# A change to a kernel

A Trainium2 kernel in raw Bass. Each change is traced through the code before it is run; then its result is given, and at the end why.

## The inputs

The reference program's inputs, by name, type and shape:

~~~text
x: float32 [128, 32, 256]
itok_B_1_198: int32 [128]
itok_Bx257_0_4111: int32 [128, 257]
itok_B_37_3939: int32 [128]
L0_cond_weights: float32 [200, 32, 32]
L1_cond_Wq: float32 [256, 256]
L1_cond_Wk: float32 [128, 256]
L1_cond_Wv: float32 [128, 256]
L1_cond_Wo: float32 [256, 256]
L1_cond_q_norm_scale: float32 [32]
L1_cond_k_norm_scale: float32 [32]
L1_cond_k_blocks: float32 [4112, 4, 16, 32]
L1_cond_v_blocks: float32 [4112, 4, 16, 32]
~~~

## The kernel

This version passes the check below. Parts that the changes do not touch are left out, as marked.

~~~python
import numpy as np
import concourse.bass as bass
from concourse import mybir
from contextlib import ExitStack
F32 = mybir.dt.float32
I32 = mybir.dt.int32
ALU = mybir.AluOpType
ACT = mybir.ActivationFunctionType
AX = mybir.AxisListType
P = 128
B, T, D = 128, 32, 256
H, G, HD = 8, 4, 32
H2 = H // G
HALF = HD // 2
BLOCK, WINDOW = 16, 128
NBLK = 257
CACHE = 16 * NBLK
CONDS = 200
EPS = 1e-6
THETA = 10000.0
SCALE = 256.0 ** (-0.5)
BW = G * BLOCK * HD
TOK = G * HD
TPS = P // T
NT = B // TPS
NG = NT // 2
SLOTS = 11
PADDED = 16
BACK = WINDOW // BLOCK
WR = 3
KEYS = SLOTS * BLOCK
CH = KEYS // 2
NW = WR * B
SKIP = 65536.0
BIG = float(2.0 ** 100)
HUGE = 3.0e38
TWO_PI_A, TWO_PI_B = 6.28125, 0.0019350051879882812
TWO_PI_C = float(2 * np.pi - TWO_PI_A - TWO_PI_B)
ROUND = float(1.5 * 2 ** 23)
PI_IN = 3.1415925
def constants():
# ... lines 42 to 44 left out
    row = lambda a: np.tile(np.asarray(a, np.float64).reshape(1, -1), (P, 1))
# ... lines 46 to 70 left out
def build(nc, at, x, cond, table, kv_lens, l0_w, wq, wk, wv, wo, q_scale, k_scale, k_blocks, v_blocks, consts, out):
    with ExitStack() as ctx:
        def sb(name, cols, dt=F32):
            return ctx.enter_context(nc.sbuf_tensor(name, [P, cols], dt))
        def sem(name):
            return ctx.enter_context(nc.semaphore(name))
        l0_rows = nc.dram_tensor("l0_rows", (B, T * HD), F32, kind="Internal").ap()
        new_kv = nc.dram_tensor("new_kv", (B * T, 2 * TOK), F32, kind="Internal").ap()
        upd = [nc.dram_tensor(n, (NW, BW), F32, kind="Internal").ap() for n in ("updated_k", "updated_v")]
        X = sb("x_res", NT * D)
        Q = sb("q_rows", NT * D)
        CST = sb("consts", consts.shape[1])
        WO_T = sb("wo_t", H2 * D)
        RSTD_Q = sb("rstd_q", NT * H)
        small = sb("small", 520)
        ints = sb("ints", 120, I32)
        ARENA = sb("arena", 31744)
        def c(name, a=0, b=None):
            s, n = at[name]
            return CST[:, s + a:s + (n if b is None else b)]
# ... lines 91 to 93 left out
        def cut(n):
            s = used[0]
            used[0] += n
            return small[:, s:s + n]
# ... lines 98 to 107 left out
        def icut(n):
            s = n_cols[0]
            n_cols[0] += n
            return ints[:, s:s + n]
# ... lines 112 to 114 left out
        def region(s, n):
            return ARENA[:, s:s + n]
        BASE = [[region(4096 * j + 2048 * kv, BW) for kv in range(2)] for j in range(WR)]
        W_RAW = region(0, 1536).rearrange("p (o d) -> p o d", d=D)
        TBL_I = ARENA[:, 1536:1536 + NBLK].bitcast(I32)
        TBL = region(1536 + NBLK, NBLK)
        ANG = [region(2050 + 512 * i, NT * HALF) for i in range(3)]
        EQ = region(3586, WR * NW)
        JUNK = region(4738, NW)
        ROWS = region(5122, 512)
        CAND = region(5634, WR * BLOCK * B).rearrange("p (o j b) -> p o j b", j=WR, b=B)
        DIAG = region(11778, 512)
        MATCHES = region(5634, SLOTS * NW)
        LHS = [region(5634 + 4224 + P * i, P) for i in range(2)]
        R0 = 12288
        MERGE = [region(R0 + 4096 * j, BLOCK * 2 * TOK) for j in range(WR)]
        ROW = region(R0, NT * 2 * TOK).rearrange("p (j c) -> p j c", c=2 * TOK)
        A1 = R0 + 8192
        L0_W = region(A1, NT * HD).rearrange("p (j d) -> p j d", d=HD)
        W_DIAG = [region(A1 + 1024 + P * i, P) for i in range(2)]
        W_QKV = region(A1 + 1280, 2 * 512).rearrange("p (c n) -> p c n", c=2)
        X1S = [region(A1 + 2304 + D * i, D) for i in range(2)]
        X1T = [region(A1 + 2816 + D * i, D) for i in range(2)]
        SQ, TA, TB = (region(24576 + 1024 * i, 1024) for i in range(3))
        TABS = [region(27648 + 1024 * i, NT * HD).rearrange("p (j d) -> p j d", d=HD) for i in range(4)]
        COS_Q, SIN_Q, COS_K, SIN_K = TABS
        KG = [region(2048 * i, BW) for i in range(2)]
        VG = [region(4096 + 2048 * i, BW) for i in range(2)]
        KT = [region(8192 + 2048 * i, BW) for i in range(2)]
        VT = [region(12288 + 2048 * i, BW) for i in range(2)]
        PR = [region(16384 + H * KEYS * i, H * KEYS).rearrange("p (h k) -> p h k", k=KEYS) for i in range(2)]
        PT = [region(19200 + 2048 * i, 2048) for i in range(2)]
        VR = [region(23296 + 1024 * i, 1024) for i in range(2)]
        QD = [region(25344 + 1024 * i, 1024).rearrange("p (h n) -> p h n", n=P) for i in range(2)]
        AT = [region(27392 + D * i, D) for i in range(2)]
        RB = region(27904, D)
        Y = [region(28160 + D * i, D) for i in range(2)]
        R32 = [region(28672 + D * i, D) for i in range(2)]
        QS = [region(29184 + D * i, D) for i in range(2)]
        MASK = [region(29696 + KEYS * i, KEYS) for i in range(2)]
        LOWER = region(30048, KEYS)
        NMAX = [region(30224 + H * i, H) for i in range(2)]
        SUMS = [region(30240 + H * i, H) for i in range(2)]
        PS = [ctx.enter_context(nc.psum_tensor(f"bank{i}", [P, 512], F32)) for i in range(8)]
        consts_in, ints_in, w_in, gain_in, l0_got, l0_kept, l0_in = (sem(n) for n in (
            "consts_in", "ints_in", "w_in", "gain_in", "l0_got", "l0_kept", "l0_in"))
        x_in, cond_in = sem("x_in"), sem("cond_in")
        dve_step, pool_step, act_step = sem("dve_step"), sem("pool_step"), sem("act_step")
# ... lines 163 to 166 left out
        turned, kept_w, angles, sines, cosines, gains, tables = (sem(n) for n in (
            "turned", "kept_w", "angles", "sines", "cosines", "gains", "tables"))
# ... lines 169 to 178 left out
        k_in = [sem(f"k_in{i}") for i in range(2)]
        v_in = [sem(f"v_in{i}") for i in range(2)]
        kt_set, vt_set, q_scaled, qd_set, mask_set = (sem(n) for n in (
            "kt_set", "vt_set", "q_scaled", "qd_set", "mask_set"))
        scored, masked, probs, p_turned, p_kept, v_turned, v_kept = (sem(n) for n in (
            "scored", "masked", "probs", "p_turned", "p_kept", "v_turned", "v_kept"))
        r_set, r_spread, r_kept, summed_o, o_scaled, y_done, y_set = (sem(n) for n in (
            "r_set", "r_spread", "r_kept", "summed_o", "o_scaled", "y_done", "y_set"))
        y_sent = [sem(f"y_sent{i}") for i in range(2)]
        KC, KN = 4, NT // 4
        QC, QN = 8, NT // 8
        block = ctx.enter_context(nc.Block())
        @block.sync
        def _(sp):
            sp.dma_start(kv_i, kv_lens.rearrange("(b o) -> b o", o=1)).then_inc(ints_in, 16)
            sp.dma_start(TBL_I, table).then_inc(ints_in, 16)
            sp.dma_start(CST[:, :], consts).then_inc(consts_in, 16)
            sp.dma_start(W_RAW[:, 0:2, :], wq.rearrange("(o p) d -> p o d", p=P)).then_inc(w_in, 16)
            sp.dma_start(W_RAW[:, 2, :], wk).then_inc(w_in, 16)
            sp.dma_start(W_RAW[:, 3, :], wv).then_inc(w_in, 16)
            for o in range(2):
                for e in range(H2):
                    sp.dma_start(W_RAW[:, 4 + o, P * e:P * (e + 1)].rearrange("p (g d) -> p g d", d=HD),
                                 wo[P * o:P * (o + 1), :].rearrange("p (g e d) -> p e g d", e=H2, d=HD)[:, e]).then_inc(w_in, 16)
            sp.dma_start(qk_gain[:, 0:HD], q_scale.rearrange("(o d) -> o d", o=1).to_broadcast([P, HD])).then_inc(gain_in, 16)
            sp.dma_start(qk_gain[:, 2 * HD:3 * HD], k_scale.rearrange("(o d) -> o d", o=1).to_broadcast([P, HD])).then_inc(gain_in, 16)
            sp.wait_ge(l0_got, 16)
            sp.dma_start(l0_rows, Q[:, 0:T * HD]).then_inc(l0_kept, 16)
            x_tiles = x.rearrange("(j s) c t -> (s c) j t", s=TPS)
            for n in range(2):
                sp.dma_start(x3[:, 16 * n:16 * n + 16, :], x_tiles[:, 16 * n:16 * n + 16, :]).then_inc(x_in, 16)
            sp.wait_ge(l0_kept, 16)
            sp.dma_start(L0_W, l0_rows.rearrange("(j s) (c d) -> (s c) j d", s=TPS, d=HD)).then_inc(l0_in, 16)
            for n in range(KC):
                sp.wait_ge(k_roped, n + 1)
                sp.dma_start(new_kv.rearrange("(j p) c -> p j c", p=P)[:, KN * n:KN * (n + 1), :],
                             ROW[:, KN * n:KN * (n + 1), :]).then_inc(kv_stored, 16)
            for j in range(WR):
                sp.wait_ge(merged_k, j + 1)
                sp.dma_start(upd[0][P * j:P * (j + 1), :], BASE[j][0]).then_inc(upd_stored, 16)
                sp.wait_ge(merged_v, j + 1)
                sp.dma_start(upd[1][P * j:P * (j + 1), :], BASE[j][1]).then_inc(upd_stored, 16)
            out_tiles = out.rearrange("(j s) c t -> j (s c) t", s=TPS)
            with sp.Fori(0, NG) as g:
                for b2 in range(2):
                    sp.wait_ge(y_set, 2 * g + b2 + 1)
                    sp.dma_start(out_tiles[bass.ds(2 * g + b2, 1)].rearrange("o p t -> p (o t)"),
                                 Y[b2]).then_inc(y_sent[b2], 16)
            for b2 in range(2):
                sp.wait_ge(y_sent[b2], 16 * NG)
        @block.gpsimd
        def _(pool):
            steps = [0]
            def link(ins):
                steps[0] += 1
                ins.then_inc(pool_step, 1)
                pool.wait_ge(pool_step, steps[0])
# ... lines 236 to 244 left out
            def w_diag(j, slot):
                pool.tensor_tensor(W_DIAG[slot].rearrange("p (s d) -> p s d", s=TPS),
                                   L0_W[:, bass.ds(j, 1), :].to_broadcast([P, TPS, HD]),
                                   c("same_quadrant").rearrange("p (s d) -> p s d", s=TPS),
                                   ALU.mult).then_inc(w_diag_set, 1)
# ... lines 250 to 291 left out
            for j in range(WR):
                for kv, cache in enumerate((k_blocks, v_blocks)):
                    pool.indirect_dma_start(BASE[j][kv], None, cache.rearrange("n g o d -> n (g o d)"),
                                            bass.IndirectOffsetOnAxis(base_idx[:, j:j + 1], 0),
                                            bounds_check=CACHE - 1, oob_is_err=False).then_inc(base_in[j], 16)
            pool.wait_ge(kv_stored, 16 * KC)
            for j in range(WR):
                pool.wait_ge(laid_k, j + 1)
                pool.wait_ge(laid_v, j + 1)
                for o in range(BLOCK):
                    pool.indirect_dma_start(MERGE[j][:, 2 * TOK * o:2 * TOK * (o + 1)], None, new_kv,
                                            bass.IndirectOffsetOnAxis(win_idx[:, BLOCK * j + o:BLOCK * j + o + 1], 0),
                                            bounds_check=B * T - 1, oob_is_err=False).then_inc(won_in[j], 16)
            pool.wait_ge(upd_stored, 16 * 2 * WR)
            for i in range(2):
                pool.memset(KG[i], 0.0).then_inc(cleared, 1)
                pool.memset(VG[i], 0.0).then_inc(cleared, 1)
            pool.wait_ge(cleared, 4)
            def gather(g):
                for buf, got, cache in ((KG, k_in, k_blocks), (VG, v_in, v_blocks)):
                    pool.indirect_dma_start(buf[g % 2], None, cache.rearrange("n g o d -> n (g o d)"),
                                            bass.IndirectOffsetOnAxis(idx_cache[:, g:g + 1], 0),
                                            bounds_check=CACHE - 1, oob_is_err=False).then_inc(got[g % 2], 16)
                for buf, got, new in ((KG, k_in, upd[0]), (VG, v_in, upd[1])):
                    pool.wait_ge(got[g % 2], 32 * (g // 2) + 16)
                    pool.indirect_dma_start(buf[g % 2], None, new,
                                            bass.IndirectOffsetOnAxis(idx_upd[:, g:g + 1], 0),
                                            bounds_check=NW - 1, oob_is_err=False).then_inc(got[g % 2], 16)
            gather(0)
            gather(1)
            pool.wait_ge(q_rstd, QC)
            for n in range(NT):
                if n >= 2:
                    pool.wait_ge(qd_set, n - 1)
                pool.tensor_tensor(QS[n % 2].rearrange("p (h d) -> p h d", d=HD),
                                   q3[:, n, :].rearrange("p (h d) -> p h d", d=HD),
                                   RSTD_Q[:, H * n:H * (n + 1)].unsqueeze(2).to_broadcast([P, H, HD]),
                                   ALU.mult).then_inc(q_scaled, 1)
                if n % 2 == 1 and n // 2 + 2 < NG:
                    pool.wait_ge(kt_set, n // 2 + 1)
                    pool.wait_ge(vt_set, n // 2 + 1)
                    gather(n // 2 + 2)
        @block.vector
        def _(dve):
            steps = [0]
            def link(ins):
                steps[0] += 1
                ins.then_inc(dve_step, 1)
                dve.wait_ge(dve_step, steps[0])
            dve.wait_ge(ints_in, 32)
# ... lines 342 to 358 left out
            for j in range(WR):
                dve.tensor_scalar(DIAG[:, B * j:B * (j + 1)], c("ident"), blk[:, BACK + j:BACK + j + 1], None,
                                  ALU.mult).then_inc(diag_set, 1)
            dve.tensor_scalar(DIAG[:, NW:NW + B], c("ident"), r_f, None, ALU.mult).then_inc(diag_set, 1)
            dve.tensor_copy(base_idx, blk[:, BACK:BACK + WR]).then_inc(base_set, 1)
            dve.wait_ge(spread_ps, 1)
# ... lines 365 to 449 left out
            with dve.Fori(0, QC) as n:
# ... lines 451 to 454 left out
                dve.wait_ge(q_squared, n + 1)
                dve.tensor_reduce(ss, SQ.rearrange("p (h d) -> p h d", d=HD), AX.X, ALU.add).then_inc(q_summed, 1)
                dve.tensor_tensor(ta, qt, COS_Q[:, tiles, :].unsqueeze(2).to_broadcast(wide), ALU.mult).then_inc(dve_step, 1)
                for half in range(2):
                    dve.tensor_tensor(tb[:, :, :, HALF * half:HALF * (half + 1)],
# ... lines 460 to 462 left out
                dve.wait_ge(dve_step, base + 4 * n + 3)
                dve.tensor_tensor(qt, ta, tb, ALU.add).then_inc(dve_step, 1)
                dve.wait_ge(q_root, n + 1)
                dve.reciprocal(RSTD_Q[:, bass.ds(QN * H * n, QN * H)], sd).then_inc(q_rstd, 1)
                dve.wait_ge(dve_step, base + 4 * n + 4)
            steps[0] = base + 4 * QC
# ... lines 469 to 473 left out
            dve.wait_ge(upd_stored, 16 * 2 * WR)
            for b2 in range(2):
                link(dve.memset(QD[b2], 0.0))
            def by_key(buf):
                return buf.rearrange("p (g k o) -> p g o k", g=G, o=BLOCK)
            def turn_k(g, p):
                dve.wait_ge(k_in[p], 16 * (g - p) + 32)
                dve.transpose(by_key(KT[p]), KG[p].rearrange("p (g o d) -> p g o d", g=G, d=HD)).then_inc(kt_set, 1)
            def turn_v(g, p):
                dve.wait_ge(v_in[p], 16 * (g - p) + 32)
                dve.transpose(by_key(VT[p]), VG[p].rearrange("p (g o d) -> p g o d", g=G, d=HD)).then_inc(vt_set, 1)
            unit = dve.alloc_register("units_scored")
            dve.reg_mov(unit, 0)
            def spread_q(n, b2):
                dve.wait_ge(q_scaled, n + 1)
                for rg in range(TPS):
                    ins = dve.transpose(QD[b2][T * rg:T * (rg + 1), :, T * rg:T * (rg + 1)],
                                        QS[b2][T * rg:T * (rg + 1), :].rearrange("p (h d) -> p h d", d=HD))
                ins.then_inc(qd_set, 1)
            def mask(n, b2):
                dve.tensor_scalar(LOWER, c("neg_dist"), lo[:, bass.ds(n, 1)], 0.0, ALU.add, ALU.max).then_inc(mask_set, 1)
                dve.wait_ge(mask_set, 2 * n + 1)
                dve.scalar_tensor_tensor(MASK[b2], c("dist"), hi[:, bass.ds(n, 1)], LOWER, ALU.subtract, ALU.max).then_inc(mask_set, 1)
            def lower(n, b2, g):
                dve.wait_ge(mask_set, 2 * n + 2)
                dve.reg_add(unit, unit, 1)
                dve.wait_ge(upd_stored, 16 * 2 * WR)
                dve.wait_ge(scored, unit)
                for h2 in range(H2):
                    h = H2 * g + h2
                    dve.tensor_tensor_reduce(out=PR[b2][:, h, :], in0=PS[g % 2][:, KEYS * h2:KEYS * (h2 + 1)],
                                             in1=MASK[b2], scale=1.0, scalar=HUGE, op0=ALU.add, op1=ALU.min,
                                             accum_out=NMAX[b2][:, h:h + 1]).then_inc(masked, 1)
            def invert(n, b2):
                dve.wait_ge(probs, 8 * n + 8)
                dve.reciprocal(R32[b2].rearrange("p (e g d) -> p e g d", e=H2, g=G),
                               SUMS[b2].rearrange("p (g e) -> p e g", e=H2).unsqueeze(3)
                               .to_broadcast([P, H2, G, HD])).then_inc(r_set, 1)
            def scale_o(n, b2):
                dve.wait_ge(summed_o, n + 1)
                dve.wait_ge(r_kept, n + 1)
                dve.tensor_tensor(AT[b2], PS[5][:, D * b2:D * (b2 + 1)], RB, ALU.mult).then_inc(o_scaled, 1)
            def add_res(n, b2, sent):
                dve.wait_ge(y_done, n + 1)
                if sent is not None:
                    dve.wait_ge(y_sent[b2], sent)
                dve.tensor_tensor(Y[b2], PS[7][:, D * b2:D * (b2 + 1)],
                                  X[:, bass.ds(D * n, D)], ALU.add).then_inc(y_set, 1)
            def tiles4(i, first=False, last=False):
                for m in range(4):
                    n, b2, p = 4 * i + m, m % 2, m // 2
                    g = 2 * i + p
                    lower(n, b2, 0)
                    if not (first and m < 2):
                        add_res(n - 2, b2, None if first and m < 4 else 16 * (2 * i + p - 1))
                    if not (last and m == 3):
                        spread_q(n + 1, 1 - b2)
                        mask(n + 1, 1 - b2)
                    lower(n, b2, 1)
                    if not (first and m == 0):
                        invert(n - 1, 1 - b2)
                    if not (last and p == 1):
                        (turn_k, turn_v)[b2](g + 1, 1 - p)
                    lower(n, b2, 2)
                    lower(n, b2, 3)
                    if not (first and m == 0):
                        scale_o(n - 1, 1 - b2)
            turn_k(0, 0)
            turn_v(0, 0)
            spread_q(0, 0)
            mask(0, 0)
            tiles4(0, first=True)
            with dve.Fori(1, NT // 4 - 1) as i:
                tiles4(i)
            tiles4(NT // 4 - 1, last=True)
            add_res(NT - 2, 0, 16 * (NG - 1))
            invert(NT - 1, 1)
            scale_o(NT - 1, 1)
            add_res(NT - 1, 1, 16 * (NG - 1))
        @block.scalar
        def _(act):
            for n in range(3):
                act.wait_ge(turned, n + 1)
                if n < 2:
                    act.activation(W_QKV[:, n, :], PS[n][:, :], ACT.Copy).then_inc(kept_w, 1)
                else:
                    act.activation(WO_T[:, :], PS[2][:, :], ACT.Copy).then_inc(kept_w, 1)
            act.wait_ge(rows_ps, 1)
            act.activation(ROWS, PS[7][:, :], ACT.Copy).then_inc(rows_set, 1)
            act.wait_ge(angles, 1)
            act.activation(ANG[1], ANG[0], ACT.Sin).then_inc(sines, 1)
            act.activation(ANG[2], ANG[0], ACT.Sin, scale=0.5).then_inc(sines, 1)
            def x1(j, slot):
                act.wait_ge(l0_done, j + 1)
                act.activation(X1S[slot], PS[slot][:, 0:D], ACT.Copy).then_inc(x1_set, 1)
                act.activation(X[:, bass.ds(D * j, D)], PS[slot][:, 0:D], ACT.Copy).then_inc(x1_set, 1)
            def turned_x1(j, slot):
                act.wait_ge(x1_turned, j + 1)
                act.activation(X1T[slot], PS[2 + slot][:, 0:D], ACT.Copy).then_inc(x1t_set, 1)
            def keep_qkv(j, slot):
                act.wait_ge(qkv_done, j + 1)
                act.activation(ROW[:, bass.ds(j, 1), :].rearrange("p o c -> p (o c)"), PS[4 + slot][:, D:2 * D], ACT.Copy).then_inc(kv_kept, 1)
                act.activation(Q[:, bass.ds(D * j, D)], PS[4 + slot][:, 0:D], ACT.Copy).then_inc(act_step, 1)
            def root(n, done, got):
                act.wait_ge(got, n + 1)
                act.activation(sd, ss, ACT.Sqrt, bias=c("eps"), scale=1.0 / HD).then_inc(done, 1)
            def chunk(k, last=False):
                for u in range(KN):
                    j, slot = KN * k + u, u % 2
                    turned_x1(j, slot)
                    if not (last and u == KN - 1):
                        x1(j + 1, 1 - slot)
                    keep_qkv(j, slot)
# ... lines 587 to 594 left out
            for j in range(WR):
                act.wait_ge(base_in[j], 32)
                act.activation(MERGE[j].rearrange("p (o c) -> p o c", o=BLOCK)[:, :, 0:TOK]
                               .rearrange("p o (g d) -> p g o d", g=G),
                               BASE[j][0].rearrange("p (g o d) -> p g o d", g=G, o=BLOCK), ACT.Copy).then_inc(laid_k, 1)
            act.wait_ge(act_step, NT)
            def square_q(n):
                act.activation(SQ, Q[:, bass.ds(QN * D * n, QN * D)], ACT.Square).then_inc(q_squared, 1)
            square_q(0)
            with act.Fori(0, QC - 1) as n:
# ... lines 605 to 607 left out
            for j in range(WR):
                act.wait_ge(won_in[j], 16 * BLOCK)
                act.activation(BASE[j][0].rearrange("p (g o d) -> p g o d", g=G, o=BLOCK),
                               MERGE[j].rearrange("p (o c) -> p o c", o=BLOCK)[:, :, 0:TOK]
                               .rearrange("p o (g d) -> p g o d", g=G), ACT.Copy).then_inc(merged_k, 1)
            def exps(n, b2, g):
                for h2 in range(H2):
                    h = H2 * g + h2
                    act.wait_ge(masked, 8 * n + h + 1)
                    act.activation(PR[b2][:, h, :], PR[b2][:, h, :], ACT.Exp, bias=NMAX[b2][:, h:h + 1], scale=-1.0,
                                   accum_out=SUMS[b2][:, h:h + 1]).then_inc(probs, 1)
            def keep_p(n, b2, g):
                act.wait_ge(p_turned, 4 * n + g + 1)
                act.activation(PT[b2][0:CH, 512 * g:512 * (g + 1)], PS[2 + g % 2][0:CH, :], ACT.Copy).then_inc(p_kept, 1)
            def keep_v(n, b2, ch):
                act.wait_ge(v_turned, 2 * n + ch + 1)
                act.activation(VR[b2][0:CH, 512 * ch:512 * (ch + 1)], PS[4][0:CH, :], ACT.Copy).then_inc(v_kept, 1)
            def keep_r(n):
                act.wait_ge(r_spread, n + 1)
                act.activation(RB, PS[6][:, 0:D], ACT.Copy).then_inc(r_kept, 1)
            def tiles4(i, first=False):
                for m in range(4):
                    n, b2 = 4 * i + m, m % 2
                    exps(n, b2, 0)
                    if not (first and m == 0):
                        keep_p(n - 1, 1 - b2, 3)
                    keep_v(n, b2, 0)
                    exps(n, b2, 1)
                    keep_v(n, b2, 1)
                    keep_p(n, b2, 0)
                    exps(n, b2, 2)
                    exps(n, b2, 3)
                    if not (first and m == 0):
                        keep_r(n - 1)
                    keep_p(n, b2, 1)
                    keep_p(n, b2, 2)
            tiles4(0, first=True)
            with act.Fori(1, NT // 4) as i:
                tiles4(i)
            keep_p(NT - 1, 1, 3)
            keep_r(NT - 1)
        @block.tensor
        def _(pe):
            ident = c("ident")
            pe.wait_ge(consts_in, 16)
            pe.wait_ge(w_in, 16 * 7)
            for half in range(2):
                for o in range(4):
                    ins = pe.transpose(PS[half][:, P * o:P * (o + 1)], W_RAW[:, o, P * half:P * (half + 1)], ident)
                ins.then_inc(turned, 1)
            for e in range(H2):
                for o in range(2):
                    ins = pe.transpose(PS[2][:, D * e + P * o:D * e + P * (o + 1)],
                                       W_RAW[:, 4 + o, P * e:P * (e + 1)], ident)
            ins.then_inc(turned, 1)
            pe.wait_ge(spread_rhs, 2)
            pe.matmul(PS[6][:, 0:2 * NT], c("token_of_seq"), by_tile, start=True, stop=True).then_inc(spread_ps, 1)
            pe.wait_ge(diag_set, 4)
            pe.matmul(PS[7][:, :], c("ones"), DIAG, start=True, stop=True).then_inc(rows_ps, 1)
            def layer0(j, slot):
                pe.wait_ge(w_diag_set, j + 1)
                pe.matmul(PS[slot][:, 0:D], W_DIAG[slot], X[:, bass.ds(D * j, D)], start=True, stop=True).then_inc(l0_done, 1)
            def turn(j, slot):
                pe.wait_ge(x1_set, 2 * j + 2)
                for half in range(2):
                    ins = pe.transpose(PS[2 + slot][:, P * half:P * (half + 1)], X1S[slot][:, P * half:P * (half + 1)], ident)
                ins.then_inc(x1_turned, 1)
            def project(j, slot):
                pe.wait_ge(x1t_set, j + 1)
                for half in range(2):
                    ins = pe.matmul(PS[4 + slot][:, :], X1T[slot][:, P * half:P * (half + 1)], W_QKV[:, half, :],
                                    start=(half == 0), stop=(half == 1))
                ins.then_inc(qkv_done, 1)
            pe.wait_ge(x_in, 32)
            pe.wait_ge(kept_w, 3)
# ... lines 683 to 694 left out
            for i in range(2):
                ins = pe.matmul(PS[6][:, NG * i:NG * (i + 1)], LHS[i], c("in_group"), start=True, stop=True)
            ins.then_inc(idx_ps, 1)
            def keys_of(buf, g, b2):
                return buf[:, 512 * g + 256 * b2:512 * g + 256 * b2 + KEYS]
            def turn_v(n, b2, p, ch):
                for g in range(G):
                    ins = pe.transpose(PS[4][0:CH, P * g:P * (g + 1)],
                                       keys_of(VT[p], g, b2)[:, CH * ch:CH * (ch + 1)], ident)
                ins.then_inc(v_turned, 1)
            def turn_p(n, b2, g):
                pe.wait_ge(probs, 8 * n + 2 * g + 2)
                for ch in range(2):
                    for h2 in range(H2):
                        at_ = P * (H2 * ch + h2)
                        ins = pe.transpose(PS[2 + g % 2][0:CH, at_:at_ + P],
                                           PR[b2][:, H2 * g + h2, CH * ch:CH * (ch + 1)], ident)
                ins.then_inc(p_turned, 1)
            def attend(n, b2):
                pe.wait_ge(p_kept, 4 * n + 4)
                pe.wait_ge(v_kept, 2 * n + 2)
                o_ps = PS[5][:, D * b2:D * (b2 + 1)].rearrange("p (e t) -> p e t", e=H2)
                for rg in range(TPS):
                    for ch in range(2):
                        for g in range(G):
                            ins = pe.matmul(
                                o_ps[HD * g:HD * (g + 1), :, T * rg:T * (rg + 1)],
                                VR[b2][0:CH, 512 * ch + P * g + HD * rg:512 * ch + P * g + HD * (rg + 1)],
                                PT[b2][0:CH, 512 * g + 256 * ch:512 * g + 256 * (ch + 1)]
                                .rearrange("p (e t) -> p e t", e=H2)[:, :, T * rg:T * (rg + 1)],
                                start=(ch == 0), stop=(ch == 1), tile_position=(0, HD * g), skip_group_check=True)
                ins.then_inc(summed_o, 1)
            def spread_r(n, b2):
                pe.wait_ge(r_set, n + 1)
                for e in range(H2):
                    ins = pe.matmul(PS[6][:, P * e:P * (e + 1)], R32[b2][:, P * e:P * (e + 1)], ident, start=True, stop=True)
                ins.then_inc(r_spread, 1)
            def project_o(n, b2):
                pe.wait_ge(o_scaled, n + 1)
                for e in range(H2):
                    ins = pe.matmul(PS[7][:, D * b2:D * (b2 + 1)], AT[b2][:, P * e:P * (e + 1)], WO_T[:, D * e:D * (e + 1)],
                                    start=(e == 0), stop=(e == H2 - 1))
                ins.then_inc(y_done, 1)
            def tiles4(i, first=False):
                for m in range(4):
                    n, b2, p = 4 * i + m, m % 2, m // 2
                    if b2 == 0:
                        pe.wait_ge(kt_set, 2 * i + p + 1)
                    before = not (first and m == 0)
                    pe.wait_ge(qd_set, n + 1)
                    for g in range(G):
                        if g >= 2:
                            pe.wait_ge(masked, 8 * n + 2 * (g - 1))
                        elif before:
                            pe.wait_ge(masked, 8 * n + 2 * (g - 1))
                        for h2 in range(H2):
                            ins = pe.matmul(PS[g % 2][:, KEYS * h2:KEYS * (h2 + 1)], QD[b2][:, H2 * g + h2, :],
                                            keys_of(KT[p], g, b2), start=True, stop=True)
                        ins.then_inc(scored, 1)
                        if g == 1:
                            if b2 == 0:
                                pe.wait_ge(vt_set, 2 * i + p + 1)
                            turn_v(n, b2, p, 0)
                            if before:
                                pe.wait_ge(p_kept, 4 * n - 2)
                                turn_p(n - 1, 1 - b2, 3)
                        if g == 2:
                            pe.wait_ge(v_kept, 2 * n + 1)
                            turn_v(n, b2, p, 1)
                            if before:
                                pe.wait_ge(p_kept, 4 * n - 1)
                            turn_p(n, b2, 0)
                    if before:
                        attend(n - 1, 1 - b2)
                        spread_r(n - 1, 1 - b2)
                        pe.wait_ge(p_kept, 4 * n)
                    turn_p(n, b2, 1)
                    pe.wait_ge(p_kept, 4 * n + 1)
                    turn_p(n, b2, 2)
                    if before:
                        project_o(n - 1, 1 - b2)
            tiles4(0, first=True)
            with pe.Fori(1, NT // 4) as i:
                tiles4(i)
            pe.wait_ge(p_kept, 4 * NT - 2)
            turn_p(NT - 1, 1, 3)
            attend(NT - 1, 1)
            spread_r(NT - 1, 1)
            project_o(NT - 1, 1)
def kernel(x, itok_B_1_198, itok_Bx257_0_4111, itok_B_37_3939, L0_cond_weights, L1_cond_Wq, L1_cond_Wk, L1_cond_Wv,
           L1_cond_Wo, L1_cond_q_norm_scale, L1_cond_k_norm_scale, L1_cond_k_blocks, L1_cond_v_blocks):
    import concourse.bacc as bacc
    from concourse.bass_utils import run_bass_kernel_spmd
    nc = bacc.Bacc("TRN2", target_bir_lowering=False, num_devices=1)
    table, at = constants()
    ins = {
        "x": x, "cond": itok_B_1_198, "table": itok_Bx257_0_4111, "kv_lens": itok_B_37_3939, "l0_w": L0_cond_weights,
        "wq": L1_cond_Wq, "wk": L1_cond_Wk, "wv": L1_cond_Wv, "wo": L1_cond_Wo,
        "q_scale": L1_cond_q_norm_scale, "k_scale": L1_cond_k_norm_scale,
        "k_blocks": L1_cond_k_blocks, "v_blocks": L1_cond_v_blocks, "consts": table,
    }
    arrays = {f"in_{n}": np.ascontiguousarray(a) for n, a in ins.items()}
    aps = {n: nc.dram_tensor(f"in_{n}", a.shape, mybir.dt.from_np(a.dtype), kind="ExternalInput").ap()
           for n, a in ((k[3:], v) for k, v in arrays.items())}
    out = nc.dram_tensor("out", (B, T, D), F32, kind="ExternalOutput").ap()
    build(nc, at, out=out, **aps)
    return run_bass_kernel_spmd(nc, [arrays], core_ids=[0]).results[0]["out"]
~~~

## The check

Each version is built for the chip and then run in the instruction-level simulator with its race detector on. The run must end, and the outputs must be finite and agree with the reference within bounds. A version can fail by a data race, a semaphore race, a deadlock, NaN or inf, wrong values, a read of memory that it has not written, or a refusal by the build. The simulator fills memory that was never written with NaN and refuses most reads of bytes that still belong to an earlier tile.

## Change 1, to the kernel above

~~~diff
--- before.py
+++ after.py
@@ -156,6 +156,9 @@
         NMAX = [region(30224 + H * i, H) for i in range(2)]
         SUMS = [region(30240 + H * i, H) for i in range(2)]
         PS = [ctx.enter_context(nc.psum_tensor(f"bank{i}", [P, 512], F32)) for i in range(8)]
+        S_BANK = ((0, 1, 2, 0), (1, 2, 0, 1))
+        S_AGO = ((2, 2, 5, 3), (3, 3, 3, 3))
+        O_PS, R_PS, Y_PS = PS[6][:, 0:D], PS[7][:, 0:D], PS[7][:, D:2 * D]
         consts_in, ints_in, w_in, gain_in, l0_got, l0_kept, l0_in = (sem(n) for n in (
             "consts_in", "ints_in", "w_in", "gain_in", "l0_got", "l0_kept", "l0_in"))
         x_in, cond_in = sem("x_in"), sem("cond_in")
@@ -182,8 +185,8 @@
             "kt_set", "vt_set", "q_scaled", "qd_set", "mask_set"))
         scored, masked, probs, p_turned, p_kept, v_turned, v_kept = (sem(n) for n in (
             "scored", "masked", "probs", "p_turned", "p_kept", "v_turned", "v_kept"))
-        r_set, r_spread, r_kept, summed_o, o_scaled, y_done, y_set = (sem(n) for n in (
-            "r_set", "r_spread", "r_kept", "summed_o", "o_scaled", "y_done", "y_set"))
+        inverted, r_set, r_spread, r_kept, summed_o, o_scaled, y_done, y_set = (sem(n) for n in (
+            "inverted", "r_set", "r_spread", "r_kept", "summed_o", "o_scaled", "y_done", "y_set"))
         y_sent = [sem(f"y_sent{i}") for i in range(2)]
         KC, KN = 4, NT // 4
         QC, QN = 8, NT // 8
@@ -328,8 +331,8 @@
                                    RSTD_Q[:, H * n:H * (n + 1)].unsqueeze(2).to_broadcast([P, H, HD]),
                                    ALU.mult).then_inc(q_scaled, 1)
                 if n % 2 == 1 and n // 2 + 2 < NG:
-                    pool.wait_ge(kt_set, n // 2 + 1)
-                    pool.wait_ge(vt_set, n // 2 + 1)
+                    pool.wait_ge(kt_set, n + 1)
+                    pool.wait_ge(vt_set, n + 1)
                     gather(n // 2 + 2)
         @block.vector
         def _(dve):
@@ -474,14 +477,11 @@
             dve.wait_ge(upd_stored, 16 * 2 * WR)
             for b2 in range(2):
                 link(dve.memset(QD[b2], 0.0))
-            def by_key(buf):
-                return buf.rearrange("p (g k o) -> p g o k", g=G, o=BLOCK)
-            def turn_k(g, p):
-                dve.wait_ge(k_in[p], 16 * (g - p) + 32)
-                dve.transpose(by_key(KT[p]), KG[p].rearrange("p (g o d) -> p g o d", g=G, d=HD)).then_inc(kt_set, 1)
-            def turn_v(g, p):
-                dve.wait_ge(v_in[p], 16 * (g - p) + 32)
-                dve.transpose(by_key(VT[p]), VG[p].rearrange("p (g o d) -> p g o d", g=G, d=HD)).then_inc(vt_set, 1)
+            def turn(buf, turned, got, done, g, p, half):
+                dve.wait_ge(got[p], 16 * (g - p) + 32)
+                cols = slice(BW // 2 * half, BW // 2 * (half + 1))
+                dve.transpose(turned[p][:, cols].rearrange("p (g k o) -> p g o k", g=G // 2, o=BLOCK),
+                              buf[p][:, cols].rearrange("p (g o d) -> p g o d", g=G // 2, d=HD)).then_inc(done, 1)
             unit = dve.alloc_register("units_scored")
             dve.reg_mov(unit, 0)
             def spread_q(n, b2):
@@ -501,55 +501,67 @@
                 dve.wait_ge(scored, unit)
                 for h2 in range(H2):
                     h = H2 * g + h2
-                    dve.tensor_tensor_reduce(out=PR[b2][:, h, :], in0=PS[g % 2][:, KEYS * h2:KEYS * (h2 + 1)],
+                    dve.tensor_tensor_reduce(out=PR[b2][:, h, :], in0=PS[S_BANK[b2][g]][:, KEYS * h2:KEYS * (h2 + 1)],
                                              in1=MASK[b2], scale=1.0, scalar=HUGE, op0=ALU.add, op1=ALU.min,
                                              accum_out=NMAX[b2][:, h:h + 1]).then_inc(masked, 1)
             def invert(n, b2):
                 dve.wait_ge(probs, 8 * n + 8)
-                dve.reciprocal(R32[b2].rearrange("p (e g d) -> p e g d", e=H2, g=G),
-                               SUMS[b2].rearrange("p (g e) -> p e g", e=H2).unsqueeze(3)
-                               .to_broadcast([P, H2, G, HD])).then_inc(r_set, 1)
+                dve.reciprocal(SUMS[b2], SUMS[b2]).then_inc(inverted, 1)
+                dve.wait_ge(inverted, n + 1)
+                dve.tensor_copy(R32[b2].rearrange("p (e g d) -> p e g d", e=H2, g=G),
+                                SUMS[b2].rearrange("p (g e) -> p e g", e=H2).unsqueeze(3)
+                                .to_broadcast([P, H2, G, HD])).then_inc(r_set, 1)
             def scale_o(n, b2):
                 dve.wait_ge(summed_o, n + 1)
                 dve.wait_ge(r_kept, n + 1)
-                dve.tensor_tensor(AT[b2], PS[5][:, D * b2:D * (b2 + 1)], RB, ALU.mult).then_inc(o_scaled, 1)
+                dve.tensor_tensor(AT[b2], O_PS, RB, ALU.mult).then_inc(o_scaled, 1)
             def add_res(n, b2, sent):
                 dve.wait_ge(y_done, n + 1)
                 if sent is not None:
                     dve.wait_ge(y_sent[b2], sent)
-                dve.tensor_tensor(Y[b2], PS[7][:, D * b2:D * (b2 + 1)],
-                                  X[:, bass.ds(D * n, D)], ALU.add).then_inc(y_set, 1)
-            def tiles4(i, first=False, last=False):
-                for m in range(4):
-                    n, b2, p = 4 * i + m, m % 2, m // 2
-                    g = 2 * i + p
+                dve.tensor_tensor(Y[b2], Y_PS, X[:, bass.ds(D * n, D)], ALU.add).then_inc(y_set, 1)
+            def stage(n, m, i):
+                b2, p, loop = m % 2, m // 2 % 2, not isinstance(n, int)
+                new, prev, old = loop or n < NT, loop or 1 <= n <= NT, loop or n >= 2
+                g = 2 * i + p
+                more = loop or (g + 1 < NG if new else False)
+                if new:
                     lower(n, b2, 0)
-                    if not (first and m < 2):
-                        add_res(n - 2, b2, None if first and m < 4 else 16 * (2 * i + p - 1))
-                    if not (last and m == 3):
-                        spread_q(n + 1, 1 - b2)
-                        mask(n + 1, 1 - b2)
+                if loop or n >= 3:
+                    sent = 16 * (g - 2 if b2 == 0 else g - 1)
+                    add_res(n - 3, 1 - b2, sent if loop or n >= 5 else None)
+                if loop or n + 1 < NT:
+                    spread_q(n + 1, 1 - b2)
+                if new:
                     lower(n, b2, 1)
-                    if not (first and m == 0):
-                        invert(n - 1, 1 - b2)
-                    if not (last and p == 1):
-                        (turn_k, turn_v)[b2](g + 1, 1 - p)
+                if loop or n + 1 < NT:
+                    mask(n + 1, 1 - b2)
+                if prev:
+                    invert(n - 1, 1 - b2)
+                turn_args = ((KG, KT, k_in, kt_set), (VG, VT, v_in, vt_set))[b2]
+                if more:
+                    turn(*turn_args, g + 1, 1 - p, 0)
+                if new:
                     lower(n, b2, 2)
+                if old:
+                    scale_o(n - 2, b2)
+                if new:
                     lower(n, b2, 3)
-                    if not (first and m == 0):
-                        scale_o(n - 1, 1 - b2)
-            turn_k(0, 0)
-            turn_v(0, 0)
+                if more:
+                    turn(*turn_args, g + 1, 1 - p, 1)
+            for half in range(2):
+                turn(KG, KT, k_in, kt_set, 0, 0, half)
+            for half in range(2):
+                turn(VG, VT, v_in, vt_set, 0, 0, half)
             spread_q(0, 0)
             mask(0, 0)
-            tiles4(0, first=True)
+            for n in range(4):
+                stage(n, n, 0)
             with dve.Fori(1, NT // 4 - 1) as i:
-                tiles4(i)
-            tiles4(NT // 4 - 1, last=True)
-            add_res(NT - 2, 0, 16 * (NG - 1))
-            invert(NT - 1, 1)
-            scale_o(NT - 1, 1)
-            add_res(NT - 1, 1, 16 * (NG - 1))
+                for m in range(4):
+                    stage(4 * i + m, m, i)
+            for n in range(NT - 4, NT + 3):
+                stage(n, n % 4, n // 4)
         @block.scalar
         def _(act):
             for n in range(3):
@@ -618,34 +630,32 @@
                                    accum_out=SUMS[b2][:, h:h + 1]).then_inc(probs, 1)
             def keep_p(n, b2, g):
                 act.wait_ge(p_turned, 4 * n + g + 1)
-                act.activation(PT[b2][0:CH, 512 * g:512 * (g + 1)], PS[2 + g % 2][0:CH, :], ACT.Copy).then_inc(p_kept, 1)
+                act.activation(PT[b2][0:CH, 512 * g:512 * (g + 1)], PS[3 + g % 2][0:CH, :], ACT.Copy).then_inc(p_kept, 1)
             def keep_v(n, b2, ch):
                 act.wait_ge(v_turned, 2 * n + ch + 1)
-                act.activation(VR[b2][0:CH, 512 * ch:512 * (ch + 1)], PS[4][0:CH, :], ACT.Copy).then_inc(v_kept, 1)
+                act.activation(VR[b2][0:CH, 512 * ch:512 * (ch + 1)], PS[5][0:CH, :], ACT.Copy).then_inc(v_kept, 1)
             def keep_r(n):
                 act.wait_ge(r_spread, n + 1)
-                act.activation(RB, PS[6][:, 0:D], ACT.Copy).then_inc(r_kept, 1)
-            def tiles4(i, first=False):
+                act.activation(RB, R_PS, ACT.Copy).then_inc(r_kept, 1)
+            def stage(n, m):
+                b2, loop = m % 2, not isinstance(n, int)
+                new, prev, old = loop or n < NT, loop or 1 <= n <= NT, loop or n >= 2
+                for g in range(G):
+                    if new:
+                        exps(n, b2, g)
+                    if old and g == 0:
+                        keep_r(n - 2)
+                    if prev and g in (1, 2):
+                        keep_v(n - 1, 1 - b2, g - 1)
+                    if prev:
+                        keep_p(n - 1, 1 - b2, g)
+            for n in range(4):
+                stage(n, n)
+            with act.Fori(1, NT // 4) as i:
                 for m in range(4):
-                    n, b2 = 4 * i + m, m % 2
-                    exps(n, b2, 0)
-                    if not (first and m == 0):
-                        keep_p(n - 1, 1 - b2, 3)
-                    keep_v(n, b2, 0)
-                    exps(n, b2, 1)
-                    keep_v(n, b2, 1)
-                    keep_p(n, b2, 0)
-                    exps(n, b2, 2)
-                    exps(n, b2, 3)
-                    if not (first and m == 0):
-                        keep_r(n - 1)
-                    keep_p(n, b2, 1)
-                    keep_p(n, b2, 2)
-            tiles4(0, first=True)
-            with act.Fori(1, NT // 4) as i:
-                tiles4(i)
-            keep_p(NT - 1, 1, 3)
-            keep_r(NT - 1)
+                    stage(4 * i + m, m)
+            for n in range(NT, NT + 2):
+                stage(n, n % 4)
         @block.tensor
         def _(pe):
             ident = c("ident")
@@ -697,23 +707,37 @@
             ins.then_inc(idx_ps, 1)
             def keys_of(buf, g, b2):
                 return buf[:, 512 * g + 256 * b2:512 * g + 256 * b2 + KEYS]
+            def score(n, b2, p, g):
+                ago = S_AGO[b2][g]
+                if not isinstance(n, int) or 4 * n + g >= ago:
+                    pe.wait_ge(masked, 8 * n + 2 * (g - ago + 1))
+                for h2 in range(H2):
+                    ins = pe.matmul(PS[S_BANK[b2][g]][:, KEYS * h2:KEYS * (h2 + 1)], QD[b2][:, H2 * g + h2, :],
+                                    keys_of(KT[p], g, b2), start=True, stop=True)
+                ins.then_inc(scored, 1)
             def turn_v(n, b2, p, ch):
+                if not isinstance(n, int) or 2 * n + ch >= 1:
+                    pe.wait_ge(v_kept, 2 * n + ch)
                 for g in range(G):
-                    ins = pe.transpose(PS[4][0:CH, P * g:P * (g + 1)],
+                    ins = pe.transpose(PS[5][0:CH, P * g:P * (g + 1)],
                                        keys_of(VT[p], g, b2)[:, CH * ch:CH * (ch + 1)], ident)
                 ins.then_inc(v_turned, 1)
             def turn_p(n, b2, g):
+                if not isinstance(n, int) or 4 * n + g >= 2:
+                    pe.wait_ge(p_kept, 4 * n + g - 1)
                 pe.wait_ge(probs, 8 * n + 2 * g + 2)
                 for ch in range(2):
                     for h2 in range(H2):
                         at_ = P * (H2 * ch + h2)
-                        ins = pe.transpose(PS[2 + g % 2][0:CH, at_:at_ + P],
+                        ins = pe.transpose(PS[3 + g % 2][0:CH, at_:at_ + P],
                                            PR[b2][:, H2 * g + h2, CH * ch:CH * (ch + 1)], ident)
                 ins.then_inc(p_turned, 1)
             def attend(n, b2):
+                if not isinstance(n, int) or n >= 1:
+                    pe.wait_ge(o_scaled, n)
                 pe.wait_ge(p_kept, 4 * n + 4)
                 pe.wait_ge(v_kept, 2 * n + 2)
-                o_ps = PS[5][:, D * b2:D * (b2 + 1)].rearrange("p (e t) -> p e t", e=H2)
+                o_ps = O_PS.rearrange("p (e t) -> p e t", e=H2)
                 for rg in range(TPS):
                     for ch in range(2):
                         for g in range(G):
@@ -726,61 +750,47 @@
                 ins.then_inc(summed_o, 1)
             def spread_r(n, b2):
                 pe.wait_ge(r_set, n + 1)
+                if not isinstance(n, int) or n >= 1:
+                    pe.wait_ge(y_set, n)
                 for e in range(H2):
-                    ins = pe.matmul(PS[6][:, P * e:P * (e + 1)], R32[b2][:, P * e:P * (e + 1)], ident, start=True, stop=True)
+                    ins = pe.matmul(R_PS[:, P * e:P * (e + 1)], R32[b2][:, P * e:P * (e + 1)], ident, start=True, stop=True)
                 ins.then_inc(r_spread, 1)
             def project_o(n, b2):
                 pe.wait_ge(o_scaled, n + 1)
                 for e in range(H2):
-                    ins = pe.matmul(PS[7][:, D * b2:D * (b2 + 1)], AT[b2][:, P * e:P * (e + 1)], WO_T[:, D * e:D * (e + 1)],
+                    ins = pe.matmul(Y_PS, AT[b2][:, P * e:P * (e + 1)], WO_T[:, D * e:D * (e + 1)],
                                     start=(e == 0), stop=(e == H2 - 1))
                 ins.then_inc(y_done, 1)
-            def tiles4(i, first=False):
+            def stage(n, m):
+                b2, p, p_prev = m % 2, m // 2 % 2, (m - 1) // 2 % 2
+                loop = not isinstance(n, int)
+                new, prev, old = loop or n < NT, loop or 1 <= n <= NT, loop or n >= 2
+                if new:
+                    if b2 == 0:
+                        pe.wait_ge(kt_set, n + 2)
+                    pe.wait_ge(qd_set, n + 1)
+                    score(n, b2, p, 0)
+                if old:
+                    attend(n - 2, b2)
+                    spread_r(n - 2, b2)
+                for g in range(G):
+                    if prev and g in (1, 2):
+                        if b2 == 1 and g == 1:
+                            pe.wait_ge(vt_set, n + 1)
+                        turn_v(n - 1, 1 - b2, p_prev, g - 1)
+                    if prev:
+                        turn_p(n - 1, 1 - b2, g)
+                    if new and g + 1 < G:
+                        score(n, b2, p, g + 1)
+                if old:
+                    project_o(n - 2, b2)
+            for n in range(4):
+                stage(n, n)
+            with pe.Fori(1, NT // 4) as i:
                 for m in range(4):
-                    n, b2, p = 4 * i + m, m % 2, m // 2
-                    if b2 == 0:
-                        pe.wait_ge(kt_set, 2 * i + p + 1)
-                    before = not (first and m == 0)
-                    pe.wait_ge(qd_set, n + 1)
-                    for g in range(G):
-                        if g >= 2:
-                            pe.wait_ge(masked, 8 * n + 2 * (g - 1))
-                        elif before:
-                            pe.wait_ge(masked, 8 * n + 2 * (g - 1))
-                        for h2 in range(H2):
-                            ins = pe.matmul(PS[g % 2][:, KEYS * h2:KEYS * (h2 + 1)], QD[b2][:, H2 * g + h2, :],
-                                            keys_of(KT[p], g, b2), start=True, stop=True)
-                        ins.then_inc(scored, 1)
-                        if g == 1:
-                            if b2 == 0:
-                                pe.wait_ge(vt_set, 2 * i + p + 1)
-                            turn_v(n, b2, p, 0)
-                            if before:
-                                pe.wait_ge(p_kept, 4 * n - 2)
-                                turn_p(n - 1, 1 - b2, 3)
-                        if g == 2:
-                            pe.wait_ge(v_kept, 2 * n + 1)
-                            turn_v(n, b2, p, 1)
-                            if before:
-                                pe.wait_ge(p_kept, 4 * n - 1)
-                            turn_p(n, b2, 0)
-                    if before:
-                        attend(n - 1, 1 - b2)
-                        spread_r(n - 1, 1 - b2)
-                        pe.wait_ge(p_kept, 4 * n)
-                    turn_p(n, b2, 1)
-                    pe.wait_ge(p_kept, 4 * n + 1)
-                    turn_p(n, b2, 2)
-                    if before:
-                        project_o(n - 1, 1 - b2)
-            tiles4(0, first=True)
-            with pe.Fori(1, NT // 4) as i:
-                tiles4(i)
-            pe.wait_ge(p_kept, 4 * NT - 2)
-            turn_p(NT - 1, 1, 3)
-            attend(NT - 1, 1)
-            spread_r(NT - 1, 1)
-            project_o(NT - 1, 1)
+                    stage(4 * i + m, m)
+            for n in range(NT, NT + 2):
+                stage(n, n % 4)
 def kernel(x, itok_B_1_198, itok_Bx257_0_4111, itok_B_37_3939, L0_cond_weights, L1_cond_Wq, L1_cond_Wk, L1_cond_Wv,
            L1_cond_Wo, L1_cond_q_norm_scale, L1_cond_k_norm_scale, L1_cond_k_blocks, L1_cond_v_blocks):
     import concourse.bacc as bacc
~~~

### Trace

1. The diff, in order.
 - Names: S_BANK, S_AGO; O_PS is bank 6 columns 0-255, R_PS and Y_PS are the two halves of bank 7; new semaphore `inverted`.
 - Pool: `kt_set` and `vt_set` thresholds become n + 1.
 - Vector: `turn` works on halves of KG/KT and VG/VT; `lower` reads the S_BANK bank; `invert` becomes a reciprocal in place in SUMS plus a copy to R32; `scale_o` reads O_PS and `add_res` reads Y_PS; `tiles4` becomes `stage`, run for 0-3, a loop, then `range(NT - 4, NT + 3)`.
 - Scalar: P banks 3/4, V bank 5, R_PS; `stage` with tail NT, NT+1.
 - Tensor: `score`, added waits in `turn_v`, `turn_p`, `attend`, `spread_r`; `stage` with tail NT, NT+1.

2. Constants: TPS = 4, NT = 32, NG = 16.

3. Pool thresholds. Each group now adds 2 to each of `kt_set` and `vt_set`. At n = 1, group 0 needs 2 = n + 1; at n = 27, group 13 needs 28. `gather(n // 2 + 2)` thus waits for both halves.

4. Do the score banks repeat safely? Over eight units the banks are 0,1,2,0,1,2,0,1. Unit 8 (bank 0) follows unit 6, ago 2; unit 9 follows 7, ago 2; unit 10 (bank 2) follows 5, ago 5; unit 11 follows 8, ago 3; units 4 to 7 follow 1 to 4, ago 3. All match S_AGO. `masked >= 8n + 2(g - ago + 1)` is the count at which that unit has been read. For n = 0, g = 3 it is 2, right.

5. First use of bank 2 for scores, 5 for V, 6 for O, 7 for R: could an earlier phase still read them? PE waits `qd_set >= 1`. DVE issues that transpose after `upd_stored`, which needs `merged_k` from ACT, after its `x1`, `turned_x1` and `keep_qkv` copies. The reader of the bank 6 index result is in lines left out; the gathers that use `idx_cache` feed `k_in`, on which DVE waits before `kt_set`.

6. Is bank 7, now shared, hit by two engines at once? `spread_r(n)` waits `y_set >= n`, so Y(n-1) has been read before R(n) is written or ACT reads it. `project_o(n)` waits `o_scaled >= n + 1`, which DVE gives after `r_kept >= n + 1`, so ACT has left R(n). The Trainium skill's PSUM page guards by bank and quadrant, and these waits do that. The Y pair, e = 0 then 1, has no other start flag between, so its accumulation bits survive.

7. Bank 6: `attend(n)` waits `o_scaled >= n`. Bank 5: `turn_v` waits `v_kept >= 2n + ch`, all earlier turns kept. Banks 3/4: `turn_p` waits `p_kept >= 4n + g - 1`, the turn two before kept. All are tight and right.

8. SBUF buffers. `lower(n+2, ·, 0)` rewrites PR after score(n+2, 0), which PE issues behind all `turn_p(n)`; the skill's TensorE page says matmuls complete in program order. VR and PT of parity b2 are rewritten after `v_turned`/`p_turned` of tile n in PE stage n+1, behind `attend(n-1)`. R32 is rewritten by `invert(n+2)` in stage n+3, after scored values that follow `spread_r(n)`. RB is rewritten after r_spread n+2, behind `attend(n+1)` waiting `o_scaled >= n+1`. AT: `summed_o >= n+3` follows `project_o(n)`.

9. `invert`: does the copy read stale SUMS? `dve.wait_ge(inverted, n + 1)` stands between, and calls come once per tile, so counts agree. ACT rewrites SUMS only on `masked` of tile n+2, issued behind the copy on the same queue.

10. KT and VT halves. Columns 0-1023 hold groups 0 and 1, matching `g=G // 2`. PE at even n waits `kt_set >= n + 2`: 2 at n = 0, 32 at n = 30. For V at odd n, `vt_set >= n + 1`: 2 at n = 1. `p_prev` at m = 0 is (-1)//2 % 2 = 1, right. KT[1-p] is rewritten after `scored` of tile 2g has passed, behind its last readers; VT[1-p] in stage 2g+1, behind `turn_v(2g-1)` of PE stage 2g. `more` stops turns at group 15.

11. Y waits: at n = 5, g = 2, parity 0, sent = 16, tile 0 stored. At n = 6, parity 1, g = 3, sent = 16, tile 1. At n = 4 in the loop sent = 0, trivially met; no earlier Y[1] store must be awaited before tile 1.

12. Steady-state cycle check, stage n. DVE `lower(n,0)` needs score(n,0), issued first on PE. PE `spread_r(n-2)` needs `y_set >= n-2`, from DVE `add_res(n-3)`, behind only `lower(n,0)`; that needs `project_o(n-3)` of PE stage n-1. `turn_p(n-1,2)` needs ACT's keep_p(n-1,0), behind exps(n,0) and keep_r(n-2), both served. `project_o(n-2)` needs `scale_o(n-2)`, behind `lower(n,2)`, whose score is already issued. No cycle.

13. Tails. ACT runs stages 32 and 33: `keep_r(30)`, `keep_r(31)`, and tile 31's keeps. PE runs 32 and 33: `attend(30)`, `attend(31)`. So `summed_o` ends at 32 and `r_kept` at 32. DVE runs 28 to 34. Stage 32: add_res(29), invert(31), scale_o(30). Stage 33: add_res(30), scale_o(31). Stage 34: add_res(31), then what does `if old:` do? `old` is `loop or n >= 2`, with no upper bound, so it is true at n = 34 and the build emits `scale_o(32, 0)`.

14. That call begins `dve.wait_ge(summed_o, n + 1)` with n = 32, a wait for 33. Only `attend` increments `summed_o`, once per tile, tiles 0 to 31. `r_kept >= 33` would be unmet as well. `new`, `prev` and `more` are bounded at 34, so only this call is surplus. It has no out-of-range index: AT[0], O_PS and RB are fixed, so the build has nothing there to refuse.

15. Weighing. Banks, thresholds and buffer reuse close on printed waits. The vector queue never gets past its last stage: every output tile can be stored, since `add_res(31)` precedes, but the vector engine then waits for a 33rd `summed_o` that nobody gives. This is certain on every schedule; the forecast is a hang at the end of the run.

Verdict before the run: it deadlocks (chance of passing: 3 in 100).

### Result

The version deadlocked.

~~~text
DeadlockException: Deadlock detected!
simulate(): machine quiescent with 5 timeline(s) still parked — deadlock:
  The program has branches, so an instruction said to be still to come may never run.
  Core 0: DVE is stuck at I-1841 (EventSemaphore, just before kernel.py:517): summed_o (Sem180) is 32 and must be >= 33. Everything found on this core that adds to it has run; PE I-3509 (Matmult, kernel.py:744) is the last in program order.
  Core 0: PL is stuck at I-3531 (EventSemaphore, just after kernel.py:329): barrier_Pool_Activation_PE_DVE_SP_gather (Sem96) is 3 and must be >= 4. DVE I-3526 (Drain, just after kernel.py:517) would add 1, but comes 3 instructions after I-1841, where DVE is stuck.
  Core 0: SP is stuck at I-3529 (EventSemaphore): barrier_Pool_Activation_PE_DVE_SP_release (Sem97) is 0 and must be >= 1. PL I-3532 (EventSemaphore) would add 4, but comes 1 instruction after I-3531, where PL is stuck.
  Core 0: ACT is stuck at I-3523 (EventSemaphore, just after kernel.py:639): barrier_Pool_Activation_PE_DVE_SP_release (Sem97) is 0 and must be >= 1. PL I-3532 (EventSemaphore) would add 4, but comes 1 instruction after I-3531, where PL is stuck.
  Core 0: PE is stuck at I-3525 (EventSemaphore, just after kernel.py:761): barrier_Pool_Activation_PE_DVE_SP_release (Sem97) is 0 and must be >= 1. PL I-3532 (EventSemaphore) would add 4, but comes 1 instruction after I-3531, where PL is stuck.
~~~

## Trying a fix

Steps 13 and 14 found this: DVE's `summed_o` at 32 against 33 is the surplus `scale_o(32, 0)` of stage 34. A repair has to bound the vector stage's `old` at NT + 1; the tensor and scalar tails already end there.

~~~diff
--- before.py
+++ after.py
@@ -523,5 +523,5 @@
             def stage(n, m, i):
                 b2, p, loop = m % 2, m // 2 % 2, not isinstance(n, int)
-                new, prev, old = loop or n < NT, loop or 1 <= n <= NT, loop or n >= 2
+                new, prev, old = loop or n < NT, loop or 1 <= n <= NT, loop or 2 <= n < NT + 2
                 g = 2 * i + p
                 more = loop or (g + 1 < NG if new else False)
~~~

With the bound, `scale_o` runs for tiles 0 to 31 only, and stage 34 emits just `add_res(31)`, whose `y_done` and `y_sent` counts of 32 and 240 are reached. No real tile loses a call, and loop stages are untouched. The remaining risk is a wrong value, which the hang would have kept from being compared; the printed bank and buffer reuse shows no such fault, so a pass is likely. Chance of passing: 95 in 100.

The patched version passed the check.

The pass confirms that bounding `old` cures the fault: the surplus `scale_o` call is no longer emitted, and `add_res(31)` and every real tile's calls stay. The patch adds no order and gives up no overlap and no part of the change. A bound on the `if old:` before `scale_o(n - 2, b2)` would do as well. The run does not show what a chip does, as the patched version was not run on one.

## Why change 1 failed

A wait is met only if the program holds as many increments as it asks for; the rule comes from the code and the message. Before the change, the vector tail was written out call by call and ended its `scale_o` calls at `scale_o(NT - 1, 1)`, so those calls needed no upper bound. A chip would hang too: the Trainium skill's page on debugging hangs names unsatisfiable semaphore waits as a cause. That is not run.

The trace in hindsight. Steps 13 and 14 decided it, and both hold. The message shows SP already at the closing barrier, so the output waits were met, as step 15 expected. The pass of the patched version supports steps 4 to 12 on banks, buffers and thresholds in the simulator only. Step 5 rested partly on left-out lines for the reader of the bank 6 index result. `r_kept >= 33` in step 14 is right from the code, but the failing run never reached that wait.

To carry over. When a pipelined loop is rewritten as one guarded stage function with drain stages, evaluate every guard at each drain stage of each engine, the last one included, since a guard bounded only below can emit a wait for a tile that no other engine produces.
